# A change to a kernel

A Trainium2 kernel in raw Bass. Each change is traced through the code before it is run; then its result is given, and at the end why.

## The inputs

From the reference program:

~~~python
kernel_name = 'mk_gps_d2_gnn_r8_c6ac77'
~~~

The reference program's inputs, by name, type and shape:

~~~text
x: float32 [1250, 1024]
src: int32 [20000]
dst: int32 [20000]
edge_weight: float32 [20000]
L0_gnn_qmask: float32 [50, 60, 2]
L0_gnn_W1: float32 [1024, 512]
L0_gnn_b1: float32 [512]
L0_gnn_gate_w: float32 [4, 1024, 1]
L0_gnn_gate_b: float32 [4, 1]
L0_mix_Wq: float32 [1024, 1024]
L0_mix_bq: float32 [1024]
L0_mix_Wk: float32 [1024, 1024]
L0_mix_bk: float32 [1024]
L0_mix_Wv: float32 [1024, 1024]
L0_mix_bv: float32 [1024]
L0_mix_Wo: float32 [1024, 1024]
L0_mix_bo: float32 [1024]
L0_ffn_gate: float32 [1024, 8]
L0_ffn_experts_w1: float32 [8, 1024, 512]
L0_ffn_experts_w2: float32 [8, 512, 1024]
L0_ffn_experts_w3: float32 [8, 1024, 512]
L1_gnn_bias: float32 [1024]
L1_mix_q_w: float32 [1024, 1024]
L1_mix_q_b: float32 [1024]
L1_mix_k_w: float32 [1024, 1024]
L1_mix_k_b: float32 [1024]
L1_mix_v_w: float32 [1024, 1024]
L1_mix_v_b: float32 [1024]
L1_mix_o_w: float32 [1024, 1024]
L1_mix_o_b: float32 [1024]
L1_ffn_w_gate: int32 [384, 1024]
L1_ffn_w_up: int32 [384, 1024]
L1_ffn_w_down: int32 [1024, 384]
~~~

## The kernel

This version passes the check below. Parts that the changes do not touch are left out, as marked.

~~~python
from contextlib import contextmanager, ExitStack
import math
import numpy as np
import concourse.bass as bass
from concourse import mybir
F32, F32R, I32, U32, U16, BF16 = (mybir.dt.float32, mybir.dt.float32r, mybir.dt.int32, mybir.dt.uint32,
                                  mybir.dt.uint16, mybir.dt.bfloat16)
ALU = mybir.AluOpType
ACT = mybir.ActivationFunctionType
AX = mybir.AxisListType
P = 128
N = 1250
E = 20000
D = 1024
# ... lines 15 to 18 left out
NT = len(CUTS) - 1
TM = N
PITCH = -(-N // P) * P
TC = 10
# ... lines 23 to 25 left out
EP, EK = 125, 160
NBUCK = TC * TC
# ... lines 28 to 38 left out
        self.sem = sem
# ... lines 40 to 45 left out
class Phase:
# ... lines 47 to 58 left out
    def raises(self, n, order, each=1):
        return Signal(self.sem(n), order, each)
# ... lines 61 to 66 left out
    def sb(self, n, shape, d=F32):
        return self.ctx.enter_context(self.nc.sbuf_tensor(f"{self.tag}_{n}", shape, d))
    def banks(self, count):
        return [self.ctx.enter_context(self.nc.psum_tensor(f"{self.tag}_bank{i}", [P, 512], F32))
# ... lines 71 to 84 left out
class Ahead:
# ... lines 86 to 88 left out
    def load(self, e, w_dram, s):
        e.dma_start(self.raw[:, s], w_dram[self.units[s]]).then_inc(self.loaded[s].sem, 16)
class Weights:
    def __init__(self, raw, kept, scale=None):
        self.raw, self.hi, self.lo, self.scale = raw, kept[:, 0], kept[:, 1], scale
# ... lines 94 to 129 left out
def identity(e, t, consts):
    e.memset(t[:], 1.0).then_inc(consts.sem)
    e.wait_ge(*consts["one"])
    e.affine_select(out=t[:], in_=t[:], compare_op=ALU.is_equal, fill=0.0, base=0,
                    pattern=[[1, P]], channel_multiplier=-1).then_inc(consts.sem)
# ... lines 135 to 143 left out
class Norm:
    def __init__(self, p, chunks=range(TC), rows=rows_of, depth=2):
        self.rows, self.depth = rows, depth
# ... lines 147 to 150 left out
    def at(self, t, c):
        return t[0:self.rows(c), c % self.depth:c % self.depth + 1]
    def moments_of(self, e, x, c):
        r, b = self.rows(c), c % self.depth
        for h in range(2):
            e.bn_stats(self.moments[0:r, b, h], x[:, h * (D // 2):(h + 1) * (D // 2)])
        e.drain()
        e.bn_aggr(self.mean[0:r, b], flat(self.moments[0:r, b]))
        e.drain()
        e.tensor_scalar(self.at(self.ve, c), self.mean[0:r, b, 1:2], EPS, None, ALU.add)
        e.drain()
        e.reciprocal(self.at(self.rv, c), self.at(self.ve, c)).then_inc(self.inverse.sem)
# ... lines 163 to 165 left out
    def scale(self, e, out, x, c):
        y, z, ve = (self.at(t, c) for t in (self.y, self.z, self.ve))
        e.wait_ge(*self.rooted[c])
        e.scalar_tensor_tensor(z, y, ve, y, ALU.mult, ALU.mult)
        e.drain()
        e.tensor_scalar(z, z, -0.5, 1.5, ALU.mult, ALU.add)
        e.drain()
        e.tensor_tensor(y, y, z, ALU.mult)
        e.drain()
        return e.tensor_scalar(out, x, self.mean[0:self.rows(c), c % self.depth, 0:1], y, ALU.subtract, ALU.mult)
class Resident:
# ... lines 177 to 195 left out
    def load(self, e, w_dram, u):
        s = u % self.slots
        if u - self.slots >= self.made:
            e.wait_ge(*self.low[u - self.slots])
        e.dma_start(self.raw[:, s], w_dram[u]).then_inc(self.signals[s].sem, 16)
    def make_high(self, e, u):
        s = u % self.slots
        e.wait_ge(*self.loaded[u])
        e.activation(self.hi[u], self.raw[:, s], ACT.Copy).then_inc(self.high.sem)
# ... lines 205 to 214 left out
def sort_and_embed(nc, xh, xl, x_dram, w_dram, bias_dram, x1, res, dram, idx, pay, spill, raw, then, xa, kept, ps, room, place, lent, xb):
    RING, PB, HR, LR, QC, TR, SHIFT = 4, 12, 3, 4, 16, 4, 17
    NB = 102
# ... lines 218 to 222 left out
    assert all(v * OVER >> SHIFT == v // TP for v in range(N)) and EP < P and EK < 256 and EP < 256 and EK % QC == 0
    with Phase(nc, "em") as p:
        sb = p.sb
        C, U = range(TC), range(KC)
# ... lines 227 to 230 left out
        ld, consts = p.raises("ld", ["bias"], 16), p.raises("consts", ["one", "ident"])
        normed, turned, high, low = (p.raises(n_, C) for n_ in ("normed", "turned", "high", "low"))
        done, evicted, summed = (p.raises(n_, C) for n_ in ("done", "evicted", "summed"))
        PIECES, QS = range(NP), range(EK // QC)
# ... lines 235 to 241 stand in the diff
        keys_in = [p.raises(f"keys_in{b}", range(b, len(QS), TR), 16) for b in range(TR)]
        hot_done, picked, piece_summed = (p.raises(n_, PIECES) for n_ in ("hot_done", "picked", "piece_summed"))
        ranked, local = p.raises("ranked", groups), p.raises("local", groups)
        cnt_out = [p.raises(f"cnt_out{b}", range(b, NP, LR), 16) for b in range(LR)]
        cnt_in, offs = (p.raises(n_, [n_], 16) for n_ in ("cnt_in", "offs"))
        fill = p.raises("fill", range(8), 16)
        beyond, spread, based, shown, found, offset = (p.raises(n_, [n_]) for n_ in (
            "beyond", "spread", "based", "shown", "found", "offset"))
        hot_turned, gathered = p.raises("hot_turned", QS), p.raises("gathered", QS)
        first = Ahead(p, raw.rearrange("p s (h n) -> p (s h) n", n=NH), U, "first")
# ... lines 252 to 256 left out
        ident = sb("ident", [P, P])
        src, dst, wgt = sb("src", [EP, EK], I32), sb("dst", [EP, EK], I32), sb("wgt", [EP, EK])
        hs, hd = sb("hs", [EP, EK], I32), sb("hd", [EP, EK], I32)
        fs, fd, fhs, fhd = sb("fs", [EP, EK]), sb("fd", [EP, EK]), sb("fhs", [EP, EK]), sb("fhd", [EP, EK])
        key, keyb = sb("key", [EP, EK]), sb("keyb", [EP, EK], BF16)
        iob, bid, cid = sb("iob", [P, NB, 4], BF16), sb("bid", [P, 1]), sb("cid", [P, 2 * P], BF16)
        tri, ones, eye = sb("tri", [P, P], BF16), sb("ones", [P, P], BF16), sb("eye", [P, P], BF16)
        hot = room.take([EP, HR, PB, EK], BF16)
        own, lent = sb("loc", [EP + 1, LR - 1, PB, EK], BF16), lent[0:EP + 1].bitcast(BF16)
        loc = lambda i: own[:, i % LR] if i % LR < LR - 1 else lent.rearrange("p (b k) -> p b k", b=PB)
        hot_t = lambda q: raw.bitcast(BF16)[0:NBUCK, (q + 2) % TR, 0:QC * EP]
        rank, cnt, incl = room.take([EP, EK], F32), room.take([NBUCK, EK], BF16), sb("incl", [NBUCK, EK])
        bsi, bhi, blo = sb("bsi", [NBUCK, EK], I32), hs[0:NBUCK], hd[0:NBUCK]
        packs = sb("packs", [P, EK * 4], BF16)
        key_t, gm = packs[:, 0:2 * EP].rearrange("p (h n) -> p h n", n=EP), packs[0:NBUCK].rearrange("p (k f) -> p k f", f=4)
        tot, toti, nch, excl, past = (sb("tot", [NBUCK, 1]), sb("toti", [NBUCK, 1], I32), sb("nch", [NBUCK, 1], BF16),
                                      sb("excl", [NBUCK, 1]), sb("past", [NBUCK, 1]))
        ends = sb("ends", [NBUCK, 2 * P], BF16)
# ... lines 275 to 279 left out
        pos, ob, over, posi, lo7, hi7, idf, hif = fs, fd, wgt, src, hs, hd, fhs, fhd
        px = [two_banks(ps, 2 * b).rearrange("p (k n) -> p k n", n=P) for b in range(2)]
        py, pg = [ps[:, 4 + b] for b in range(2)], two_banks(ps, 6)
        got = pg[0:EP, 0:4 * EK].rearrange("p (k f) -> p k f", f=4)
        part = pg[0:EP, 512:512 + 3 * EK]
        pn = pg[:, 1000:1004]
# ... lines 286 to 289 left out
        def _(e):
            def load(c):
                if c >= RING:
                    e.wait_ge(*x_out[c % RING][c - RING])
                e.dma_start(slot(c)[0:rows_of(c)], x_dram[tokens(c)]).then_inc(x_in[c % RING].sem, 16)
            def load_hot(q):
# ... lines 296 to 307 stand in the diff
            load(3)
            e.wait_ge(*key_turned["high"])
            e.dma_start(dram["key_rows"][0:P], key_t[:, 0]).then_inc(keys_out.sem, 16)
            e.dma_start(dram["key_rows"][P:EK], key_t[0:EK - P, 1]).then_inc(keys_out.sem, 16)
            e.wait_ge(*sconsts["ones"])
            for s in range(8):
                e.dma_start(dram["slots"][:, s * NCH // 2:(s + 1) * NCH // 2], empty[:]).then_inc(fill.sem, 16)
            for c in C:
# ... lines 316 to 323 left out
                if c == 8:
                    e.wait_ge(*offset["offset"])
                    e.dma_start(dram["offs"], off[:]).then_inc(offs.sem, 16)
                if c == 8:
                    e.wait_ge(*gathered[6])
                    ahead.load(e, then, 0)
                if c == 9:
                    for s in (1, 2, 3):
                        e.wait_ge(*gathered[6 + s])
                        ahead.load(e, then, s)
# ... lines 334 to 337 left out
                for i in (2 * c, 2 * c + 1):
                    if i < NP:
                        e.wait_ge(*local[last(i)])
                        e.dma_start(dram["cnts"][i * PB:i * PB + wide(i)],
                                    loc(i)[EP:EP + 1, 0:wide(i)]).then_inc(cnt_out[i % LR].sem, 16)
                if c + RING < TC:
                    load(c + RING)
                if c == GROUPS_AT[-1]:
                    for i in range(NP - LR, NP):
                        e.wait_ge(*cnt_out[i % LR][i])
                    e.dma_start(cnt[:], dram["cnts"][0:NBUCK]).then_inc(cnt_in.sem, 16)
# ... lines 349 to 353 left out
        def _(e):
            identity(e, ident, consts)
            e.memset(tri[:], 1.0)
            e.memset(eye[:], 1.0)
            e.memset(ones[:], 1.0)
            e.memset(empty[:], -1.0).then_inc(sconsts.sem)
            e.wait_ge(*sconsts["ones"])
            e.iota(iob[:], [[1, NB], [0, 4]], base=0, channel_multiplier=0, allow_small_or_imprecise_dtypes=True)
            e.iota(bid[:], [[0, 1]], base=0, channel_multiplier=1, allow_small_or_imprecise_dtypes=True)
            e.iota(cid[:], [[1, 2 * P]], base=0, channel_multiplier=0,
                   allow_small_or_imprecise_dtypes=True).then_inc(sconsts.sem)
            e.affine_select(out=eye[:], in_=eye[:], compare_op=ALU.is_equal, fill=0.0, base=0,
                            pattern=[[1, P]], channel_multiplier=-1)
            e.affine_select(out=tri[:], in_=tri[:], compare_op=ALU.is_gt, fill=0.0, base=0,
                            pattern=[[1, P]], channel_multiplier=-1).then_inc(sconsts.sem)
        @block.tensor
        def _(e):
            def turn(c):
                r, b = rows_of(c), c % 2
                e.wait_ge(*normed[c])
                if c >= 2:
                    e.wait_ge(*low[c - 2])
                for k in U:
                    m = e.transpose(px[b][:, k, 0:r], xn[0:r, b, k * P:(k + 1) * P], ident[0:r, 0:r])
                m.then_inc(turned.sem)
            def count(m):
# ... lines 380 to 382 left out
                if m == 0:
                    e.wait_ge(*key_turned["high"])
                else:
                    e.wait_ge(*local[groups[m - 1]])
                e.matmul(pg[0:EP + 1, 0:3 * EK], tri[0:EP, 0:EP + 1], flat(hot[:, i % HR, 3 * j:3 * j + 3]),
                         start=True, stop=True).then_inc(ranked.sem)
            def add(m):
# ... lines 390 to 392 left out
                a = e.matmul(part, eye[0:EP, 0:EP], flat(loc(i)[0:EP, 3 * j:3 * j + 3]),
                             start=m == 0, stop=m == len(groups) - 1)
                if (i, j) == last(i):
                    a.then_inc(piece_summed.sem)
            def gather(q):
                e.wait_ge(*hot_turned[q])
                for k in range(QC):
# ... lines 400 to 413 stand in the diff
                if c >= 2:
                    e.wait_ge(*evicted[c - 2])
                for k in U:
                    if c == 0:
# ... lines 418 to 428 left out
                    if c == 6 and k == 5:
                        e.wait_ge(*beyond["beyond"])
                        e.matmul(pn[0:NBUCK, 0:1], tri[0:NBUCK, 0:NBUCK], nch[:], start=True, stop=True)
                        e.matmul(pn[:, 1:2], ones[0:NBUCK], nch[:], start=True, stop=True).then_inc(spread.sem)
                    if c == 6 and k == KC - 1:
                        e.wait_ge(*based["based"])
# ... lines 435 to 437 left out
                        gather(GATHER_AT[c][k - KC + 4])
                    if c == 7 and k == 0:
                        e.wait_ge(*shown["shown"])
                        for t in range(2):
# ... lines 442 to 448 stand in the diff
        @block.scalar
        def _(e):
            def split(c):
                r = rows_of(c)
                e.wait_ge(*turned[c])
                e.activation(xh[:, :, tokens(c)], px[c % 2][:, :, 0:r], ACT.Copy).then_inc(high.sem)
            def take(m):
                i, j = groups[m]
                e.wait_ge(*ranked[i, j])
                if j == 0 and i >= LR:
                    e.wait_ge(*piece_summed[i - LR])
                    e.wait_ge(*cnt_out[i % LR][i - LR])
# ... lines 461 to 473 stand in the diff
                    take(m)
                if c + 1 < TC:
                    split(c + 1)
                for m in mine[2:4]:
# ... lines 478 to 485 left out
        def _(e):
            d = e.drain
            def moments_of(c):
                e.wait_ge(*x_in[c % RING][c])
                n.moments_of(e, slot(c)[0:rows_of(c)], c)
            def scale(c):
                r = rows_of(c)
                if c >= 2:
                    e.wait_ge(*turned[c - 2])
                n.scale(e, xn[0:r, c % 2], slot(c)[0:r], c).then_inc(normed.sem)
# ... lines 496 to 500 left out
            def make_hot(i):
# ... lines 502 to 505 left out
                e.tensor_tensor(by4(hot[:, i % HR, 0:wide(i)]), by4(keyb[:].unsqueeze(1).broadcast_to([EP, wide(i), EK])),
                                iob[0:EP, b].unsqueeze(2).broadcast_to([EP, wide(i), EK // 4, 4]),
                                ALU.is_equal).then_inc(hot_done.sem)
            def pick(i):
                e.wait_ge(*local[last(i)])
                o = loc(i)[0:EP, 0:wide(i)]
                e.tensor_tensor(o, o, hot[:, i % HR, 0:wide(i)], ALU.mult).then_inc(picked.sem)
# ... lines 513 to 519 stand in the diff
            e.tensor_scalar(hs[:], fs[:], float(OVER), None, ALU.mult)
            e.tensor_scalar(hd[:], fd[:], float(OVER), None, ALU.mult)
            d()
            e.tensor_scalar(hs[:], hs[:], SHIFT, None, ALU.arith_shift_right)
            e.tensor_scalar(hd[:], hd[:], SHIFT, None, ALU.arith_shift_right)
            d()
            e.tensor_copy(fhs[:], hs[:])
# ... lines 527 to 540 stand in the diff
            make_hot(1)
            for u in range(5, KC):
                w.make_low(e, u)
            moments_of(2)
            e.wait_ge(*ld["bias"])
            for c in C:
                r, b = rows_of(c), c % 2
                if c + 1 < TC:
                    split(c + 1)
                if c == 0:
# ... lines 551 to 565 stand in the diff
                    e.wait_ge(*cnt_in["cnt_in"])
                    e.tensor_tensor_scan(incl[:], cnt[:], cnt[:], 0.0, ALU.add, ALU.max)
                    d()
                    e.tensor_scalar(tot[:], incl[:, EK - 1:EK], float(HOME * P), 0.0, ALU.subtract, ALU.max)
# ... lines 570 to 577 left out
                    e.tensor_copy(nch[:], toti[:]).then_inc(beyond.sem)
                    e.tensor_copy(gm[:, :, 0], bhi[:])
                    e.tensor_copy(gm[:, :, 1], blo[:])
                if c == 7:
                    e.wait_ge(*found["found"])
                    e.tensor_copy(bk[:], pn[:, 2:4])
# ... lines 584 to 596 left out
                    e.tensor_scalar(bkb[:], sbf[:], float(TC), float(NBUCK - TC), ALU.is_ge, ALU.mult)
                    e.tensor_scalar(far[:], far[:], float(WB), float(WB * WB), ALU.is_ge, ALU.mult)
# ... lines 599 to 609 left out
                if c == 9:
# ... lines 611 to 615 left out
                    e.scalar_tensor_tensor(ob[:], key[:], -float(HOME * P), ob[:], ALU.mult, ALU.add)
                    d()
                    e.tensor_scalar(over[:], rank[:], float(HOME * P), None, ALU.is_ge)
                    e.scalar_tensor_tensor(pos[:], key[:], float(HOME * P), rank[:], ALU.mult, ALU.add)
# ... lines 620 to 635 left out
                    e.wait_ge(*x1_out[b][c - 2])
                if c == TC - 2:
                    e.wait_ge(*x_out[2][6])
                e.tensor_tensor(x1_of(c)[0:r], py[b][0:r], bias[0:r], ALU.add).then_inc(evicted.sem)
# ... lines 640 to 645 stand in the diff
                    pick(i)
                for i in range(2 * c + 3, min(2 * c + 5, NP)):
                    make_hot(i)
                if c == 7:
# ... lines 650 to 655 stand in the diff
        stored = x_out[0:2] + x1_out
        p.hand_on(*ahead.loaded, *stored, begun)
    return ahead, stored, begun
def project(nc, tag, at, xh, xl, w_dram, base, out, raw, first, more, at_stored, base_stored, then, then_scale, xr, kept, ps, ar):
    SLOTS, MADE, BEGUN = 4, 4, 4
    with Phase(nc, tag) as p:
        C, U, HALVES = range(TC), range(KC), [slice(0, D // 2), slice(D // 2, D)]
# ... lines 663 to 666 left out
        consts = p.raises("consts", ["one", "ident"])
# ... lines 668 to 676 left out
        ident = p.sb("ident", [P, P])
        px = [two_banks(ps, 2 * b).rearrange("p (k n) -> p k n", n=P) for b in range(2)]
        py = [two_banks(ps, 4 + 2 * b) for b in range(2)]
        block = p.block()
        @block.sync
        def _(e):
# ... lines 683 to 694 left out
            for c in C:
# ... lines 696 to 698 left out
                if c == 1:
                    e.wait_ge(*w.low[KC - 1])
                    for s in range(2):
                        ahead.load(e, then, s)
# ... lines 703 to 709 left out
        def _(e):
            identity(e, ident, consts)
        @block.tensor
        def _(e):
            def turn(c):
                r, b = rows_of(c), c % 2
                e.wait_ge(*normed[c])
                if c >= 2:
                    e.wait_ge(*low[c - 2])
                for k in U:
                    m = e.transpose(px[b][:, k, 0:r], xn[0:r, k * P:(k + 1) * P], ident[0:r, 0:r])
                m.then_inc(turned.sem)
            e.wait_ge(*consts["ident"])
            for c in C:
# ... lines 724 to 728 left out
                for k in U if c else U[BEGUN:]:
                    if c == 0 and k >= MADE:
                        e.wait_ge(*w.low[k])
                    if c and k == KC - 2:
                        turn(c - 1)
# ... lines 734 to 749 left out
        def _(e):
            def split_at(c):
                e.wait_ge(*at_in[c % 2][c])
                e.activation(xh[:, :, tokens(c)], ar[:, c % 2, :, 0:rows_of(c)], ACT.Copy).then_inc(at_high.sem)
            def split(c):
# ... lines 755 to 757 left out
                e.activation(xh[:, :, tokens(c)], px[c % 2][:, :, 0:r], ACT.Copy).then_inc(high.sem)
# ... lines 759 to 808 left out
def project_and_count(nc, tag, at, w_dram, bias_dram, res, dram, c16, first, more, at_stored, xr, halves, ps, ox, ar0):
    SLOTS, MADE, HB, HOT, PAIR = 4, 4, TC // 2, 3, 2
    UN = HB * HOME
    with Phase(nc, tag) as p:
        C, U, HALVES = range(TC), range(KC), [slice(0, D // 2), slice(D // 2, D)]
# ... lines 814 to 821 left out
        s_in, b_in, consts = p.raises("s_in", ["slots"], 16), p.raises("b_in", ["bias"], 16), p.raises("consts", ["iota"])
        at_high, at_low = (p.raises(n_, C[1:]) for n_ in ("at_high", "at_low"))
        based, done, summed = (p.raises(n_, C) for n_ in ("based", "done", "summed"))
# ... lines 825 to 842 left out
        py = [two_banks(ps, b) for b in (2, 0)]
# ... lines 844 to 846 left out
        turn = {g: n for n, g in enumerate(groups)}
# ... lines 848 to 856 left out
        def _(e):
# ... lines 858 to 865 left out
            e.dma_start(slots[:], dram["slots"].rearrange("p (c f) -> p c f", f=4)[:, 0:NST]).then_inc(s_in.sem, 16)
# ... lines 867 to 869 left out
            e.dma_start(bias[:], bias_dram.broadcast_to([P, D])).then_inc(b_in.sem, 16)
            for c in range(3):
                load_x(c)
            for c in C:
                if c + 2 < TC:
                    load_at(c + 2)
                if c < WB:
                    e.wait_ge(*added[last_weighed((c, 1))])
                    move(e, dram["wmat"][nodes(c)], wacc[:, c % 2], stored[c % 2].sem)
# ... lines 879 to 888 left out
        def _(e):
            e.iota(iot[:], [[1, P]], base=0, channel_multiplier=0,
                   allow_small_or_imprecise_dtypes=True).then_inc(consts.sem)
# ... lines 892 to 940 left out
        def _(e):
            def split_at(c):
# ... lines 943 to 946 left out
                e.activation(xh[c % 2][:, :, 0:r], ar[c % 2][:, :, 0:r], ACT.Copy).then_inc(at_high.sem)
            def make_real(g):
# ... lines 949 to 952 left out
                e.activation(hr[:, n % PAIR], hd[:, turn[g] % HOT, :, 0:TP], ACT.Copy).then_inc(cast.sem)
            def scale(g, from_, to):
                n = kept[g]
                for u in range(from_, to):
                    c = slot(g) + u
                    a = e.activation(ws[:, n % PAIR, u, 0], hs[:, turn[g] % HOT, u, 0:TP], ACT.Copy,
                                     scale=whi[:, c:c + 1].bitcast(F32))
                if to == UN:
                    a.then_inc(scaled.sem)
            def note(sub):
# ... lines 963 to 965 left out
                e.activation(c16[0:TP, h * HB + f:h * HB + f + nb, nodes(i)], pc[nth[sub] % 2][0:TP, 0:nb, 0:TP],
                             ACT.Copy).then_inc(noted.sem)
            w.make_high(e, 4)
            e.wait_ge(*s_in["slots"])
            for t, field in ((s4, 0), (d4, 1)):
                e.activation(t[:], slots[:, :, field].unsqueeze(2).broadcast_to([P, NST, 4]), ACT.Copy).then_inc(fours.sem)
# ... lines 972 to 991 left out
        def _(e):
# ... lines 993 to 1028 left out
            def rebase(c):
                t = xr[0:rows_of(c), c % 3]
                e.wait_ge(*x_in[c % 3][c])
                e.tensor_tensor(t, t, bias[0:rows_of(c)], ALU.add).then_inc(based.sem)
            def evict(c):
                t = xr[0:rows_of(c), c % 3]
                e.wait_ge(*based[c])
# ... lines 1036 to 1043 left out
            e.wait_ge(*consts["iota"])
# ... lines 1045 to 1074 left out
def graph_overflow(nc, dram, c16, spill):
# ... lines 1076 to 1078 left out
    with Phase(nc, "gb") as p:
        sb, ctx = p.sb, p.ctx
        ld, st = p.raises("ld", ["slots", "wmat", "offc", "offw"], 16), p.raises("st", ["wmat"], 16)
        consts, split, counts = p.raises("consts", ["iota", "zero"]), p.raises("split", ["wlo"]), p.raises("c16", ["c16"])
# ... lines 1083 to 1103 left out
        def turn(e, sem, value):
            e.wait_ge(sem, value)
            e.sem_inc(spare, 1)
        @block.sync
        def _(e):
            with some(e):
                e.dma_start(slots[:], dram["slots"].rearrange("p (c f) -> p c f", f=4)[:, NST:]).then_inc(ld.sem, 16)
# ... lines 1111 to 1118 left out
        def _(e):
            with some(e):
                e.iota(iot[:], [[1, P]], base=0, channel_multiplier=0,
                       allow_small_or_imprecise_dtypes=True).then_inc(consts.sem)
                e.memset(cacc[:, NBUCK * TP:], 0.0)
                e.memset(wacc[:, WB * WB * TP:], 0.0).then_inc(consts.sem)
# ... lines 1125 to 1157 left out
        def _(e):
            with some(e):
# ... lines 1160 to 1165 left out
                e.wait_ge(*consts["zero"])
                e.tensor_copy(cacc[:, 0:NBUCK * TP], counted)
                def hot(i, h):
                    for field, out, sem in ((0, hs, source[h]), (1, hd, target[h])):
                        t = slots[:, bass.ds(i * BODY + h * UN, UN), field]
                        e.tensor_tensor(out[:, h], t.unsqueeze(2).broadcast_to([P, UN, P]),
                                        iot[:].unsqueeze(1).broadcast_to([P, UN, P]), ALU.is_equal).then_inc(sem)
# ... lines 1173 to 1189 left out
                e.tensor_copy(counted, cacc[:, 0:NBUCK * TP]).then_inc(counts.sem)
def attention(nc, tag, xh, xl, at, w_dram, bq_dram, bkv_dram, softly, raw, first, then, xr, xr_free, kept, ps, begun, place, onto, beside=None, taken=(), room=None):
# ... lines 1192 to 1195 left out
    with Phase(nc, tag) as p:
        p.take(*first.loaded, *taken, begun)
        J, C, T = range(PAIRS // 2), range(TC), range(NT)
# ... lines 1199 to 1209 left out
        ld, consts = p.raises("ld", ["bq"], 16), p.raises("consts", [("mask", 0), ("mask", 1), "kv"])
# ... lines 1211 to 1258 left out
        def _(e):
            def load(u):
                n = nth[u]
                if n > SLOTS:
                    e.wait_ge(*low[line[n - SLOTS]])
                e.dma_start(raw[:, n % SLOTS], w_dram[u[0] * 3 + u[1]]).then_inc(loaded[n % SLOTS].sem, 16)
            def load_bias(j):
                e.dma_start(bkv[:], bkv_dram[j:j + 1].broadcast_to([P, 2 * W2])).then_inc(bld.sem, 16)
# ... lines 1267 to 1301 left out
        def _(e):
            for a in range(2):
                for b in range(2):
                    i = e.memset(mask[64 * a:64 * a + 64, 64 * b:64 * b + 64], 1.0 if a == b else 0.0)
                i.then_inc(consts.sem)
                e.wait_ge(*consts["mask", a])
            e.memset(mf[:], 0.0)
            e.memset(kv[:, 0, :, :, W2:KW].bitcast(F32), 1.0)
            e.memset(kv[:, 1, :, :, W2:KW].bitcast(F32), 0.0).then_inc(consts.sem)
# ... lines 1311 to 1313 left out
        def _(e):
# ... lines 1315 to 1349 left out
            def gather(j, c):
                r, s = rows_of(c), chunk_nth[j, c] % RING
                if c == 0:
                    e.wait_ge(*consts["kv"])
# ... lines 1354 to 1417 left out
        def _(e):
            def hi(u):
# ... lines 1420 to 1424 left out
                e.activation(held(0, u), raw[:, nth[u] % SLOTS], ACT.Copy).then_inc(high.sem)
# ... lines 1426 to 1436 left out
            def ask_high(q, t):
# ... lines 1438 to 1441 left out
                e.activation(qh[:, tile(t)], qf[:, tile(t)], ACT.Copy).then_inc(q_high.sem)
            def den(q, t):
                if softly:
# ... lines 1445 to 1448 left out
                    e.activation(dn[n % 2][:, 0:width(t)], num_den(q, t)[1], ACT.Copy, bias=1e-6).then_inc(den_raw.sem)
            def key(j, c):
# ... lines 1451 to 1462 left out
                e.activation(kv[0:r, 0, s, :, 0:W2], f, ACT.Copy).then_inc(kv_high.sem)
            def memory(j):
                e.wait_ge(*m_raw[j])
                e.activation(mh[:, :, 0:MW], mf[:, :, 0:MW], ACT.Copy).then_inc(m_high.sem)
# ... lines 1467 to 1470 left out
            def pairs_high():
                e.wait_ge(*pairs_in["pairs"])
                e.wait_ge(*q_done[B, 2])
                e.activation(oh[:, part], ar[:, part], ACT.Copy).then_inc(at_high.sem)
            def one_high(q):
                e.wait_ge(*at_out[q, 0])
                e.activation(oh[:, q], ats[:, 0:P], ACT.Copy).then_inc(at_high.sem)
# ... lines 1478 to 1541 left out
        def _(e):
# ... lines 1543 to 1571 left out
            def key(j, c):
# ... lines 1573 to 1615 left out
            e.wait_ge(*consts["kv"])
# ... lines 1617 to 1679 left out
EX = 8
TOP = 2
NTILE = (TOP * N + EX * (P - 1)) // P
SEATS = (TC + 1) * P
SPARE = NTILE - (TOP * N + P - 1) // P
HID = 512
# ... lines 1686 to 1688 left out
def graph_layer(nc, tag, g, cnt, dram, zero, seats, res, res_stored, rows, xn, gate_dram, gate, logits, given):
    HOPS, HALF, RING, LATE, JOINT = 4, TC // 2, 4, 2, 3
    HWID = (HALF * TP, HALF * TP)
    K, T = range(HOPS), range(TC)
    ABW = -(-HALF * TP // 4) * 2
    with Phase(nc, tag) as p:
# ... lines 1695 to 1697 left out
        ld, consts = p.raises("ld", ["gb", "gate"], 16), p.raises("consts", ["zero", "one", "ident", "clear", "tri"])
# ... lines 1699 to 1725 left out
        ident, ones = given["ident"], p.sb("ones", [P, P])
# ... lines 1727 to 1741 left out
        def _(e):
            for c in T[:HALF]:
                e.dma_start(g[:, c], dram["x1"][c * TP:c * TP + P]).then_inc(x1_first.sem, 16)
                if c == 0:
                    e.dma_start(flat(gw[:]), dram["gate_w"][0:1].broadcast_to([P, 2 * NH])).then_inc(gld.sem, 16)
            e.dma_start(gb[:], dram["gate_b"].broadcast_to([P, HOPS])).then_inc(ld.sem, 16)
            for c in T[HALF:-1]:
                e.dma_start(g[:, c], dram["x1"][c * TP:c * TP + P]).then_inc(x1s.sem, 16)
            move(e, g[:, TC - 1], dram["x1"][nodes(TC - 1)], x1_last.sem)
            e.wait_ge(*blank["zero"])
            for k in K:
                if k:
                    e.wait_ge(*diag_ready[k - 1, 1])
                    e.dma_start(flat(gw[:]), dram["gate_w"][k:k + 1].broadcast_to([P, 2 * NH])).then_inc(gld.sem, 16)
                if k == 1:
# ... lines 1757 to 1759 left out
                    for c in T[:2 * HALF - 2]:
                        move(e, rows[c], res[nodes(c)], x_in[c].sem)
# ... lines 1762 to 1764 left out
            for c in EARLY:
                e.wait_ge(*added[c])
                move(e, res[nodes(c)], rows[c], x_out[c].sem)
                if c == 2:
                    for f, l in ((0, TC - 2), (1, TC - 1)):
                        e.wait_ge(*x_out[f][f])
                        e.wait_ge(*scaled[f])
                        move(e, rows[l], res[nodes(l)], x_in[l].sem)
        @block.gpsimd
        def _(e):
            e.memset(ga[:], 0.0)
            e.memset(gs[:], 0.0).then_inc(consts.sem)
# ... lines 1777 to 1782 left out
            e.memset(xn, 0.0).then_inc(consts.sem)
            e.memset(given["before"][:, 0], 0.0)
            e.memset(given["ones"][:], 1.0)
            e.memset(given["tri"][:], 1.0).then_inc(consts.sem)
            e.wait_ge(*consts["tri"])
# ... lines 1788 to 1794 left out
        def _(e):
            e.wait_ge(*consts["ident"])
# ... lines 1797 to 1807 left out
            def turn(c):
                e.wait_ge(*scaled[c])
                if c:
                    e.wait_ge(*copied[c - 1])
                for u in range(KC):
                    m = e.transpose(bank[2 + u // 4][:, u % 4 * P:u % 4 * P + TP], xn[0:TP, c, u * P:(u + 1) * P],
                                    ident[0:TP, 0:TP])
                m.then_inc(turned.sem)
# ... lines 1816 to 1870 left out
        def _(e):
# ... lines 1872 to 1882 left out
            for k in K:
                for h in range(2):
                    for s in range(TC + 1):
                        if s < TC:
# ... lines 1887 to 1895 left out
                            if h == 0:
                                if (k, s) == (0, 0):
                                    e.wait_ge(*scales["dis"])
                                e.activation(gh[0:r, s], g[0:r, s], ACT.Copy, scale=dis[0:r, s:s + 1]).then_inc(g_high.sem)
                        if s >= 1:
# ... lines 1901 to 1906 left out
                            e.activation(ah[0:r, b, 0:HWID[h]], af[0:r, (c + 2 * h) % 4, 0:HWID[h]],
                                         ACT.Copy).then_inc(a_high.sem)
# ... lines 1909 to 1928 left out
        def _(e):
# ... lines 1930 to 1937 left out
            e.wait_ge(*consts["zero"])
# ... lines 1939 to 1951 left out
            def spread(o):
# ... lines 1953 to 1968 left out
            def moments_of(c):
                t = rows[c][0:TP, NH:D]
                e.wait_ge(*x_in[c][c])
                e.tensor_tensor(t, t, g[0:TP, c], ALU.add).then_inc(added.sem)
                e.drain()
                norm.moments_of(e, rows[c][0:TP], c)
            def scale(c):
                if c == 0:
                    e.wait_ge(*consts["clear"])
                norm.scale(e, xn[0:TP, c], rows[c][0:TP], c).then_inc(scaled.sem)
# ... lines 1979 to 2077 left out
def route(nc, tag, g, res, gate, logits, seats, seat, answer, share, plan, rows, early, x_in, w_dram, exraw, given, blank):
    with Phase(nc, tag) as p:
        C, U, H, M = range(TC), range(KC), TC - len(x_in), logits.shape[1]
# ... lines 2081 to 2098 left out
        io, step, before, tri, ones, ident = (given[n_] for n_ in ("io", "step", "before", "tri", "ones", "ident"))
        first, shift = p.sb("first", [TP, EX]), p.sb("shift", [TP, EX])
# ... lines 2101 to 2103 left out
        past, jump = p.sb("past", [TP, NTILE, EX]), p.sb("jump", [TP, NTILE, EX])
# ... lines 2105 to 2152 left out
        def _(e):
            def turn(c):
                b = c % 2
                if c >= H:
                    e.wait_ge(*normed[c])
                if c >= M + 2:
                    e.wait_ge(*copied[c - 2])
                for k in U:
                    m = e.transpose(px[b][:, k, 0:TP], xn(c)[0:TP, k * P:(k + 1) * P], ident[0:TP, 0:TP])
                m.then_inc(turned.sem)
# ... lines 2163 to 2199 left out
        def _(e):
            d = e.drain
            def moments_of(c):
                e.wait_ge(*x_in[c - H][c])
                t = rows[c][0:TP, NH:D]
                e.tensor_tensor(t, t, g[0:TP, c], ALU.add).then_inc(added.sem)
                d()
                n.moments_of(e, rows[c][0:TP], c)
            def scale(c):
                e.wait_ge(*cleared[c])
                n.scale(e, xn(c)[0:TP], rows[c][0:TP], c).then_inc(normed.sem)
# ... lines 2211 to 2314 left out
def experts(nc, tag, seats, served, w_dram, plan, raw, units_in, xr, xr_free, raw_, then):
    RING = 6
    STEPS = range(NTILE + 1)
    with Phase(nc, tag) as p:
        T = range(NTILE)
        UP, DOWN = range(KC), range(KC, UNITS)
        line = [(i, u) for s in STEPS for i, part in ((s, UP), (s - 1, DOWN)) for u in part if 0 <= i < NTILE]
        turn = {unit: n for n, unit in enumerate(line)}
# ... lines 2323 to 2330 left out
        consts = p.raises("consts", ["one", "ident"])
# ... lines 2332 to 2339 left out
        ident = p.sb("ident", [P, P])
        pg, pu, ph = (p.ctx.enter_context(nc.psum_tensor(f"{tag}_{n}", [P, HID], F32)) for n in ("pg", "pu", "ph"))
        px = p.ctx.enter_context(nc.psum_tensor(f"{tag}_px", [P, KC, P], F32))
        py = p.ctx.enter_context(nc.psum_tensor(f"{tag}_py", [P, 2, HID], F32))
# ... lines 2344 to 2347 left out
        def _(e):
# ... lines 2349 to 2357 left out
            def load(i, u):
                if i:
                    e.wait_ge(*low[i - 1, u])
                e.dma_start(raw[u], w_dram[bass.ds(units[i] + u, 1)].rearrange("a p n -> p (a n)"),
                            **(dict(cond=news[i] > 0) if i or u < FIRST else {})).then_inc(loaded[u].sem, 16)
# ... lines 2363 to 2510 left out
def serve(nc, tag, xh, xl, served, answer, share, w_dram, bias_dram, bias2_dram, res, raw, first, res_stored, then, xr, served_last, kept, ps, place):
    with Phase(nc, tag) as p:
        C, U = range(TC), range(KC)
        HALVES = [slice(0, D // 2), slice(D // 2, D)]
# ... lines 2515 to 2518 left out
        ld, consts = p.raises("ld", ["bias", "bias2"], 16), p.raises("consts", ["one", "ident"])
# ... lines 2520 to 2531 left out
        ident = p.sb("ident", [P, P])
        px = [two_banks(ps, 2 * b).rearrange("p (k n) -> p k n", n=P) for b in range(2)]
        py = [two_banks(ps, 4 + 2 * b) for b in range(2)]
        block = p.block()
        @block.sync
        def _(e):
            def load(c):
                if c >= 3:
                    e.wait_ge(*x_out[c % 3][c - 3])
                move(e, xr[:, c % 3], res[nodes(c)], x_in[c % 3].sem)
# ... lines 2542 to 2576 left out
        def _(e):
            def turn(c):
                r, b = TP, c % 2
                e.wait_ge(*normed[c])
                if c >= 2:
                    e.wait_ge(*low[c - 2])
                for k in U:
                    m = e.transpose(px[b][:, k, 0:r], xn[0:r, b, k * P:(k + 1) * P], ident[0:r, 0:r])
                m.then_inc(turned.sem)
# ... lines 2586 to 2642 left out
            def scale(c):
                r = TP
                if c >= 2:
                    e.wait_ge(*turned[c - 2])
                n.scale(e, xn[0:r, c % 2], xr[0:r, c % 3], c).then_inc(normed.sem)
# ... lines 2648 to 2684 left out
def gated_mlp(nc, tag, xh, xl, up_dram, down_dram, hc, dtype, scale, res, out, raw, first, res_stored, xr, kept, ps, begun):
    units = 2 * hc
    T, C, U = range(NT), range(TC), range(hc)
    HALVES = [slice(0, D // 2), slice(D // 2, D)]
    with Phase(nc, tag) as p:
# ... lines 2690 to 2712 left out
        def _(e):
            def load(c):
                if c >= 3:
                    e.wait_ge(*stored[c % 3][c - 3])
                e.dma_start(xr[0:rows_of(c), c % 3], res[tokens(c)]).then_inc(x_in[c % 3].sem, 16)
# ... lines 2718 to 2818 left out
def build(nc, io):
    SCALE = 1.0 / 127.0
    dram = lambda n, shape, d=F32: nc.dram_tensor("scratch_" + n, shape, d).ap()
# ... lines 2822 to 2831 left out
    with ExitStack() as ctx:
        sb = lambda n, shape, d=F32: nc.sbuf_tensor(n, shape, d)
        spill = ctx.enter_context(sb("spill", [P, 1], I32))
# ... lines 2835 to 2840 left out
        def halves(layer):
            with sb(f"kept{layer}", [P, 2, 4, D], F32R) as kept, \
                    nc.psum_tensor(f"ps{layer}", [P, 8, D // 2], F32) as ps:
# ... lines 2844 to 2848 left out
        with sb("counts", [P, TC, N], U16) as cnt:
# ... lines 2850 to 2864 left out
            with sb("g", [P, TC, NH]) as g, sb("exlast", [P, UNITS - FIRST, D]) as last, \
                    sb("gate", [P, KC, EX]) as gate, sb("logits", [TP, 3, EX]) as logits, \
                    ExitStack() as more:
                rows = [xr[:, 0], xr[:, 1], xr[:, 2], raw[:, 1], raw[:, 2], last[:, 5], last[:, 6], last[:, 7],
# ... lines 2869 to 2898 left out
def kernel(**a):
# ... lines 2900 to 2912 left out
    ins = dict(
        x=g("x"),
        src=g("src").reshape(EP, EK), dst=g("dst").reshape(EP, EK), edge_weight=g("edge_weight").reshape(EP, EK),
# ... lines 2916 to 2931 left out
    io = {n: nc.dram_tensor("in_" + n, v.shape, mybir.dt.from_np(v.dtype), kind="ExternalInput").ap()
          for n, v in ins.items()}
    io["out"] = nc.dram_tensor("out_y", (N, D), F32, kind="ExternalOutput").ap()
# ... lines 2935 to 2938 left out
~~~

## The check

Each version is built for the chip and then run in the instruction-level simulator with its race detector on. The run must end, and the outputs must be finite and agree with the reference within bounds. A version can fail by a data race, a semaphore race, a deadlock, NaN or inf, wrong values, a read of memory that it has not written, or a refusal by the build. The simulator fills memory that was never written with NaN and refuses most reads of bytes that still belong to an earlier tile.

## Change 1, to the kernel above

~~~diff
--- before.py
+++ after.py
@@ -235,7 +235,7 @@
         wide = lambda i: min(PB, NB - i * PB)
         groups = [(i, j) for i in PIECES for j in range(wide(i) // 3)]
         last = lambda i: (i, wide(i) // 3 - 1)
-        e_in, sconsts = p.raises("e_in", ["src", "dst", "wgt"], 16), p.raises("sconsts", ["ones", "rows", "tri"])
+        e_in, w_in, sconsts = p.raises("e_in", ["src", "dst"], 16), p.raises("w_in", ["wgt"], 16), p.raises("sconsts", ["ones", "rows", "tri"])
         keyed, key_turned, keys_in_rows = (p.raises(n_, o) for n_, o in (
             ("keyed", ["key"]), ("key_turned", ["low", "high"]), ("keys_in_rows", ["key"])))
         keys_out = p.raises("keys_out", ["low", "high"], 16)
@@ -296,12 +296,14 @@
                 if q >= TR:
                     e.wait_ge(*gathered[q - TR])
                 e.dma_start(hot_t(q), dram["keys"][q:q + 1].broadcast_to([NBUCK, QC * EP])).then_inc(keys_in[q % TR].sem, 16)
+            load(0)
+            load(1)
             e.dma_start(src[:], dram["src"]).then_inc(e_in.sem, 16)
             e.dma_start(dst[:], dram["dst"]).then_inc(e_in.sem, 16)
-            e.dma_start(wgt[:], dram["edge_weight"]).then_inc(e_in.sem, 16)
-            load(0)
-            load(1)
-            for u in U:
+            for u in U[:2]:
+                first.load(e, w_dram, u)
+            e.dma_start(wgt[:], dram["edge_weight"]).then_inc(w_in.sem, 16)
+            for u in U[2:]:
                 first.load(e, w_dram, u)
             load(2)
             e.dma_start(bias[:], bias_dram.broadcast_to([P, NH])).then_inc(ld.sem, 16)
@@ -400,14 +402,14 @@
                     m = e.matmul(got[:, q * QC + k], hot_t(q)[:, k * EP:(k + 1) * EP], gm[:, q * QC + k],
                                  start=True, stop=True)
                 m.then_inc(gathered.sem)
+            e.wait_ge(*consts["ident"])
+            turn(0)
+            turn(1)
             e.wait_ge(*sconsts["tri"])
             e.wait_ge(*keyed["key"])
             e.matmul(pg[:, 0:EP], keyb[:, 0:P], eye[0:EP, 0:EP], start=True, stop=True)
             e.matmul(pg[0:EK - P, P:P + EP], keyb[:, P:EK], eye[0:EP, 0:EP], start=True,
                      stop=True).then_inc(keys_in_rows.sem)
-            e.wait_ge(*consts["ident"])
-            turn(0)
-            turn(1)
             for c in C:
                 r, b = rows_of(c), c % 2
                 e.wait_ge(*low[c])
@@ -442,7 +444,9 @@
                             f = e.matmul(pn[:, 2 + t:3 + t], ends[:, t * P:(t + 1) * P], ones[0:NBUCK, 0:1],
                                          start=True, stop=True)
                         f.then_inc(found.sem)
-                if c + 2 < TC:
+                    if c == 7 and k == 2:
+                        turn(c + 1)
+                if c + 2 < TC and c != 6:
                     turn(c + 2)
             e.wait_ge(*q_low["q"])
             query.begin(e, ps, xh, xl).then_inc(begun.sem)
@@ -461,13 +465,13 @@
                 e.activation(flat(loc(i)[:, 3 * j:3 * j + 3]), pg[0:EP + 1, 0:3 * EK], ACT.Copy).then_inc(local.sem)
             n.root(e, 0)
             n.root(e, 1)
-            e.wait_ge(*keys_in_rows["key"])
-            e.activation(key_t[:, 0], pg[:, 0:EP], ACT.Copy).then_inc(key_turned.sem)
-            e.activation(key_t[0:EK - P, 1], pg[0:EK - P, P:P + EP], ACT.Copy).then_inc(key_turned.sem)
             for u in U:
                 w.make_high(e, u)
                 if u == 1:
                     split(0)
+                    e.wait_ge(*keys_in_rows["key"])
+                    e.activation(key_t[:, 0], pg[:, 0:EP], ACT.Copy).then_inc(key_turned.sem)
+                    e.activation(key_t[0:EK - P, 1], pg[0:EK - P, P:P + EP], ACT.Copy).then_inc(key_turned.sem)
             for c in C:
                 mine = range(KC * c, min(KC * c + KC, len(groups))) if c in GROUPS_AT else ()
                 for m in mine[:2]:
@@ -513,7 +517,11 @@
             def turn_hot(q):
                 e.wait_ge(*keys_in[q % TR][q])
                 e.tensor_scalar(hot_t(q), hot_t(q), bid[0:NBUCK, 0:1], None, ALU.is_equal).then_inc(hot_turned.sem)
-            e.wait_ge(*e_in["wgt"])
+            moments_of(0)
+            moments_of(1)
+            scale(0)
+            scale(1)
+            e.wait_ge(*e_in["dst"])
             e.tensor_copy(fs[:], src[:])
             e.tensor_copy(fd[:], dst[:])
             d()
@@ -527,14 +535,11 @@
             e.tensor_copy(fhd[:], hd[:])
             d()
             e.scalar_tensor_tensor(keyb[:], fhd[:], float(TC), fhs[:], ALU.mult, ALU.add).then_inc(keyed.sem)
-            moments_of(0)
-            moments_of(1)
-            scale(0)
-            scale(1)
             w.make_low(e, 0)
             w.make_low(e, 1)
             split(0)
             e.wait_ge(*sconsts["rows"])
+            d()
             make_hot(0)
             for u in range(2, 5):
                 w.make_low(e, u)
@@ -551,15 +556,6 @@
                     make_hot(2)
                 if c + 2 < TC:
                     scale(c + 2)
-                if c == 6:
-                    e.wait_ge(*spread["spread"])
-                    e.tensor_copy(excl[:], pn[0:NBUCK, 0:1])
-                    e.tensor_copy(spill[:], pn[:, 1:2])
-                    d()
-                    e.tensor_copy(gm[:, :, 2:4], excl[:].unsqueeze(2).broadcast_to([NBUCK, EK, 2])).then_inc(based.sem)
-                    e.tensor_tensor(past[:], excl[:], nch[:], ALU.add)
-                    d()
-                    e.tensor_scalar(ends[:], cid[0:NBUCK], past[:, 0:1], None, ALU.is_ge).then_inc(shown.sem)
                 if c == 5:
                     e.wait_ge(*piece_summed[NP - 1])
                     e.tensor_reduce(rank[:], part.rearrange("p (b k) -> p k b", b=3), AX.X, ALU.add)
@@ -640,6 +636,15 @@
                 e.drain()
                 t = slot(c)[0:r, 0:NH]
                 e.tensor_tensor(t, t, x1_of(c)[0:r], ALU.add).then_inc(summed.sem)
+                if c == 5:
+                    e.wait_ge(*spread["spread"])
+                    e.tensor_copy(excl[:], pn[0:NBUCK, 0:1])
+                    e.tensor_copy(spill[:], pn[:, 1:2])
+                    d()
+                    e.tensor_copy(gm[:, :, 2:4], excl[:].unsqueeze(2).broadcast_to([NBUCK, EK, 2])).then_inc(based.sem)
+                    e.tensor_tensor(past[:], excl[:], nch[:], ALU.add)
+                    d()
+                    e.tensor_scalar(ends[:], cid[0:NBUCK], past[:, 0:1], None, ALU.is_ge).then_inc(shown.sem)
                 if c + 3 < TC:
                     moments_of(c + 3)
                 for i in range(2 * c, min(2 * c + 2, NP)):
@@ -650,6 +655,7 @@
                     e.scalar_tensor_tensor(key[:], fhd[:], float(TC), fhs[:], ALU.mult, ALU.add)
                     e.scalar_tensor_tensor(pay[:, :, 0], fhs[:], -float(TP), fs[:], ALU.mult, ALU.add)
                     e.scalar_tensor_tensor(pay[:, :, 1], fhd[:], -float(TP), fd[:], ALU.mult, ALU.add)
+                    e.wait_ge(*w_in["wgt"])
                     e.tensor_copy(pay[:, :, 2], wgt[:])
                     e.memset(pay[:, :, 3], 0.0)
         assert [c % RING for c in (TC - 2, TC - 1)] == [0, 1] and 6 % RING == 2
~~~

### Trace

1. The hunks in order.
 - Signals: `e_in` shrinks to src, dst; new `w_in` for wgt.
 - Sync: x chunks 0 and 1 go first, then src, dst, weight units 0 and 1, wgt on `w_in`, and units 2 to 7.
 - Tensor: `turn(0)`, `turn(1)` (px, banks 0-3) move ahead of the key matmuls (pg, bank 6).
 - Tensor: `turn(8)` moves from the end of c=6 to c=7, k=2.
 - Scalar: the two `key_t` copies move behind `split(0)`.
 - Vector: moments and scale of 0 and 1 move to the front; the first wait becomes `e_in["dst"]`; a `d()` is added before `make_hot(0)`.
 - Vector: the spread block (excl, spill, gm, past, ends) moves from the top of c=6 to the tail of c=5.
 - Vector: `w_in["wgt"]` is waited for at c=7.

2. `e_in` now totals 2 x 16 = 32, and `e_in["dst"]` is the second signal, so the wait needs the full total. No partial completion of one transfer can stand in for the other. Both src and dst have landed before `tensor_copy(fs, src)`.

3. Who reads wgt early? The printed reader is `tensor_copy(pay[:, :, 2], wgt[:])`, directly after the new wait for 16. The alias `over` is written by Vector at c=9, which is later on the same queue. `w_in` has one DMA and one order entry, so only its own completion fills it.

4. Start-up, followed across the engines. Sync issues x loads without a wait (c < RING=4), then src, dst and all eight `first.load` calls, which contain no wait. Its first printed wait in this stretch is `key_turned["high"]`, after `load(3)`. Vector runs moments 0 and 1, raising inverse. Scalar runs `n.root` 0 and 1; Vector then scales 0 and 1, raising normed. Tensor passes `consts["ident"]` and turns 0 and 1. Vector meanwhile writes keyb and raises keyed without needing Tensor. Tensor then passes `sconsts["tri"]` and `keyed`, and raises keys_in_rows.

5. Can Scalar block this? It runs make_high 0 and 1 (needs units 0 and 1, already queued), then `split(0)` (needs turned[0]), then waits for keys_in_rows. Vector's make_low 0 and 1 and `split(0)` need only what Scalar gives before that point or at it. Units 2 to 7 follow key_turned, which depends on keyed, issued before any make_low. No cycle appears.

6. Does moving the key copies expose bank 6? The key matmuls write pg columns 0:125 and 128:253. The next writer of pg is `count(0)`, which waits for `key_turned["high"]`. px is in banks 0-3, so the turns touch another bank from the one Scalar reads. The two key groups are complete single matmuls in disjoint columns, so the second start destroys no partial sum.

7. keyb read after write. Formerly the drains inside moments_of and scale stood between `scalar_tensor_tensor(keyb...)` and `make_hot(0)`. Those are gone from that place. The added `d()` directly before `make_hot(0)` replaces them. Within the moved moments and scales the relative order and drains are kept; depth is 2, so chunks 0 and 1 use separate columns, and `moments_of(2)` still follows both scales. The fs chain keeps its own drains.

8. Spread block at Vector's c=5 tail: can Tensor reach c=6, k=5 while Vector waits there? Tensor needs low[6]: Vector `split(6)` is at the top of c=5, and needs Scalar's `split(6)` at c=5, which needs turned[6] from the end of Tensor's c=4. It needs evicted[4], raised in Vector's c=4. At the end of Tensor c=5, `turn(7)` needs normed[7], from `scale(7)` at the top of Vector c=5, and low[5]. `beyond` is raised in Vector's c=5 block, since the cnt_in wait and scan follow `rank` in that block. All of these precede the new wait. evicted[5] and summed[5] are issued before it too.

9. Does `moments_of(8)`, now behind spread, close a cycle? It feeds `scale(8)` at Vector c=6. Tensor's c=6 up to k=5 uses chunk 6 only. Scalar would at most wait for inverse[8] after its `split(6)`, and the spread path needs nothing from Scalar beyond that. The root placement in the loop is left out, but no printed link makes spread depend on chunk 8.

10. Data of the moved block. pn is pg 1000:1004, in bank 7; `part` is 512:992 in the same bank. The pn matmuls start a group there, but only after `beyond`, which follows the rank reduction over part. Vector then reads pn columns 0 and 1, drains, writes gm 2:4 and raises based. Tensor waits for based at k=7. nch was written at the c=5 top, with the eviction drain between. excl and past each have a `d()` before their reader, and cid was covered by `sconsts["rows"]`. gm fields 0 and 1 were issued earlier on Vector, with drains before based.

11. `turn(8)` at c=7, k=2. Could Vector c=7, whose top is `split(8)`, block Tensor before k=2? Tensor needs low[7] (top of Vector c=6), evicted[5] and shown (both by the c=5 tail), and normed[8] (`scale(8)` at Vector c=6). The printed gather index `k - KC + 4` becomes nonnegative at k=4, after the turn. So Tensor reaches k=2 without Vector's c=7. Vector's c=6 eviction needs done[6], which follows c=6's Tensor work as before, with based earlier.

12. px[0] at that turn: inside `turn`, `low[6]` is waited for, covering Scalar's and Vector's use of chunk 6. py for c=7 is bank 5, apart from banks 0-1, so the transposes' start flags spare its running sum. turned stays in order: 7 at the end of c=5, 8 in c=7, 9 at the end of c=7. The `c != 6` guard removes exactly the duplicate of 8. Vector `scale(9)` waits for turned[7], already raised.

13. The ends matmul at c=7, k=0 waits for shown, raised at the c=5 tail; Vector reads pn 2:4 at c=7 after found. The omitted gather schedule and turn_hot calls are not in the diff; spread is issued before the based wait that protects completed gm fields.

14. Weighing: no step leaves an unordered access or a closed wait cycle. The riskiest new access is the keyb read in `make_hot(0)`, closed by the added `d()`; the riskiest wait is spread in c=5, closed by `split(6)` and `scale(7)` at that iteration's top. The forecast is a pass, with the remaining doubt in omitted lines.

Verdict before the run: it passes the check (chance of passing: 86 in 100).

### Result

The version passed the check. It also gave the right result on a Trainium2 chip.

## Why change 1 passed

A near version failed with a semaphore race:

~~~text
SemaphoreRace: DVE (I-1073) waits for semaphore $121 em_e_in >= 32, which can be met by SP (I-54) (incremented it to 16), SP (I-55) (incremented it to 32) and also by SP (I-55) (incremented it to 32), SP (I-58) (incremented it to 48): on hardware the wait may pass after either.
~~~

From that version to this one:

~~~diff
--- before.py
+++ after.py
@@ -236,5 +236,5 @@
         groups = [(i, j) for i in PIECES for j in range(wide(i) // 3)]
         last = lambda i: (i, wide(i) // 3 - 1)
-        e_in, sconsts = p.raises("e_in", ["src", "dst", "wgt"], 16), p.raises("sconsts", ["ones", "rows", "tri"])
+        e_in, w_in, sconsts = p.raises("e_in", ["src", "dst"], 16), p.raises("w_in", ["wgt"], 16), p.raises("sconsts", ["ones", "rows", "tri"])
         keyed, key_turned, keys_in_rows = (p.raises(n_, o) for n_, o in (
             ("keyed", ["key"]), ("key_turned", ["low", "high"]), ("keys_in_rows", ["key"])))
@@ -303,5 +303,5 @@
             for u in U[:2]:
                 first.load(e, w_dram, u)
-            e.dma_start(wgt[:], dram["edge_weight"]).then_inc(e_in.sem, 16)
+            e.dma_start(wgt[:], dram["edge_weight"]).then_inc(w_in.sem, 16)
             for u in U[2:]:
                 first.load(e, w_dram, u)
@@ -540,4 +540,5 @@
             split(0)
             e.wait_ge(*sconsts["rows"])
+            d()
             make_hot(0)
             for u in range(2, 5):
@@ -655,5 +656,5 @@
                     e.scalar_tensor_tensor(pay[:, :, 0], fhs[:], -float(TP), fs[:], ALU.mult, ALU.add)
                     e.scalar_tensor_tensor(pay[:, :, 1], fhd[:], -float(TP), fd[:], ALU.mult, ALU.add)
-                    e.wait_ge(*e_in["wgt"])
+                    e.wait_ge(*w_in["wgt"])
                     e.tensor_copy(pay[:, :, 2], wgt[:])
                     e.memset(pay[:, :, 3], 0.0)
~~~

The place where this reordering could most easily have broken is the early wait for the edge lists. Vector now waits for `e_in["dst"]`, 32 on the semaphore, while the `wgt` load may still be in flight. In the near version that load also did `.then_inc(e_in.sem, 16)`. The message says the wait for `em_e_in >= 32` can be met by SP I-54 and I-55, and also by I-55 and I-58, which takes the total to 48. By the order of the loads these are likely `src`, `dst` and `wgt`. So the wait could pass with `src` not landed, and `tensor_copy(fs[:], src[:])` would read stale bytes.

The line that keeps it right is `p.raises("w_in", ["wgt"], 16)`, with `.then_inc(w_in.sem, 16)` on the load. `e_in` then has exactly two increments, and 32 needs both. The Trainium skill's DMA page states the rule: transfers finish independently, and another DMA's completions can fill a shared count. The kernel before the change shared one semaphore safely because it waited for `e_in["wgt"]`, the full 48.

The near version also lacked the `d()` before `make_hot(0)`. Its message does not speak of that, and no run shows the drain missing alone.

The trace in hindsight. Step 2 decided it: `e_in` totals 32 and the wait needs both loads. Step 3 gives the other half, that `w_in` is filled by one DMA.

The pass settles, for the checker, the doubts of steps 5, 8, 9 and 11 about wait cycles, and the chip run gave the right result too. Step 9 rests on left-out lines for the root placement, and step 13 on the unprinted gather schedule. Step 8 takes `beyond` as raised in the c=5 block: the `cnt_in` wait follows the `rank` reduction directly, but lines 570 to 577, just before `beyond` is raised, are left out. Step 7's point that the added `d()` replaces the drains of the moved calls is sound reading, but a version lacking only it was not run.

To carry over. When a wait is moved to an earlier entry of a semaphore that several DMAs raise, check whether a later DMA's increment can already be in flight and fill that count; if so, it needs its own semaphore, or an order that puts it after the wait or after the increments that the wait counts.
